# A change to a kernel

A Trainium2 kernel in raw Bass. Each change is traced through the code before it is run; then its result is given, and at the end why.

## The inputs

From the reference program:

~~~python
kernel_name = 'mk_seq_postln_d2_jaxref_r8_3cc907'
~~~

The reference program's inputs, by name, type and shape:

~~~text
L0_attn_x: float32 [4, 512, 128]
L0_attn_w_qkv: float32 [128, 384]
L0_attn_wo: float32 [128, 128]
L0_attn_lambda_q1: float32 [8]
L0_attn_lambda_q2: float32 [8]
L0_attn_lambda_k1: float32 [8]
L0_attn_lambda_k2: float32 [8]
L0_attn_norm_w: float32 [16, 8]
L0_ffn_w_gate: float32 [352, 128]
L0_ffn_w_up: float32 [352, 128]
L0_ffn_w_down: float32 [128, 352]
L1_attn_Wq: float32 [128, 1024]
L1_attn_bq: float32 [1024]
L1_attn_Wk: float32 [128, 256]
L1_attn_bk: float32 [256]
L1_attn_Wv: float32 [128, 256]
L1_attn_bv: float32 [256]
L1_attn_Wo: float32 [1024, 128]
L1_attn_bo: float32 [128]
L1_ffn_Wr: float32 [128, 8]
L1_ffn_br: float32 [8]
L1_ffn_ln_g: float32 [128]
L1_ffn_ln_b: float32 [128]
L1_ffn_W1: float32 [8, 128, 512]
L1_ffn_b1: float32 [8, 512]
L1_ffn_W2: float32 [8, 512, 128]
L1_ffn_b2: float32 [8, 128]
~~~

## The kernel

This version passes the check below. Parts that the changes do not touch are left out, as marked.

~~~python
from contextlib import ExitStack
import concourse.bass as bass
from concourse import mybir
ALU = mybir.AluOpType
ACT = mybir.ActivationFunctionType
AX = mybir.AxisListType.X
F32 = mybir.dt.float32
BF16 = mybir.dt.bfloat16
U32 = mybir.dt.uint32
P = 128
BATCH, T, E = 4, 512, 128
NT = T // P
A_LEAD = 13
H0, HD0 = 16, 8
NG = 8
HF = 4
NTERM = 6
Q_PART = (0, 0, 1, 1, 0, 2)
K_PART = (0, 1, 0, 1, 2, 0)
M_ROW = NTERM * 16
LAMBDA_INIT = 0.8
RMS_EPS = 1e-6
FF0 = 352
FCH = (128, 128, 96)
QB = 16
NQ, NKV, D1 = 16, 4, 64
WID = (512, 384, 256, 128)
POFF = (0, 512, 1024, 896)
PW = 1280
A1_BANK = (4, 5, 7)
NE, FF1 = 8, 512
LN_EPS = 1e-5
NEG = -1e30
EXPONENT = 0x7F800000
QK_ORDER = (8, 0, 1, 9, 10, 11, 2, 3, 4, 5, 6, 7)
QK_EARLY = 3
A1_FIRST = {3: (0, 3), 4: (3, 6), 5: (6, 9), 6: (9, 12), 7: (12, 16)}
KEYS_AFTER = {3: (0, 1, 2, 5, 6, 7), 4: (3, 4)}
A1_TILES = ((0, 6), (6, 11), (11, 16), (16, 16), (16, 16))
NORMS = ("norm1", "experts", "att0", "ffn0", "moe")
TURNS = ("router", "experts", "ffn0", "att1")
EXPERTS = ((0, 1, 2), (3, 4), (5, 6), (7, 8))
def counts(names, first):
    return {name: i + 1 for i, name in enumerate(n for n in names if not (first and n in ("norm1", "router", "experts", "moe")))}
def build(nc, x, w_qkv, wo, lq1, lq2, lk1, lk2, norm_w, w_gate, w_up, w_down,
# ... lines 46 to 48 left out
    parts_dram = nc.dram_tensor("qk_parts", (2, 3, P, T), BF16, kind="Internal").ap()
    with ExitStack() as ctx:
        def sb(name, shape, dt=F32):
            return ctx.enter_context(nc.sbuf_tensor(name, shape, dt))
        row_signals = []
        def sem(name):
            return ctx.enter_context(nc.semaphore(name))
        def sig(name):
            row_signals.append(sem(name))
            return row_signals[-1]
        cst = sb("cst", [P, P + HF + 1 + NE])
        ident, jmask = cst[:, 0:P], cst[:, P:P + HF]
        rot_sign, rank = cst[:, P + HF:P + HF + 1], cst[:, P + HF + 1:]
        bmask = sb("bmask", [P, 3, P], BF16)
        identb, mask_qk, mask_kq = bmask[:, 0], bmask[:, 1], bmask[:, 2]
        rope_sb = sb("rope_sb", [P, 2, T])
        ones3 = sb("ones3", [P, P], BF16)
        eps = sb("eps", [P, 2])
# ... lines 67 to 88 left out
        XN = sb("XN", [P, NT, E])
        XP = sb("XP", [P, NT, E])
        xnT = sb("xnT", [P, T])
        X = sb("X", [P, NT, E])
        Z = sb("Z", [P, NT, E])
# ... lines 94 to 97 left out
        KPAD = sb("KPAD", [P, NG * HF * T], BF16)
        PROB = sb("PROB", [P, 2 * 4 * PW])
        SH = sb("SH", [P, 6144])
        kpad = KPAD[:, :].rearrange("p (g j n) -> p g j n", g=NG, j=HF)
        prob0 = PROB[:, 0:2 * HF * 2 * T].rearrange("p (s j k n) -> p s j k n", s=2, j=HF, k=2)
        prob1 = PROB[:, :].rearrange("p (s h n) -> p s h n", s=2, h=4)
# ... lines 104 to 109 left out
        mx = sb("mx", [P, 2, 16])
        mrem = sb("mrem", [P, 16])
        mparts = sb("mparts", [P, 2, 48], BF16)
        mrow = sb("mrow", [48, P], BF16)
# ... lines 114 to 118 left out
        on = SH2[:, 2432:2944].rearrange("p (d h q) -> p d h q", h=H0, q=NT)
# ... lines 120 to 123 left out
        qa, qn = (PROB[:, 4352 + 1408 * i:4352 + 1408 * (i + 1)] for i in range(2))
        w_in = PROB[:, 0:1120]
        wk_in = PROB[:, 7168:7424]
        masks_in = PROB[:, 7424:7680]
        lam_in = PROB[:, 7680:7712].rearrange("p (a n) -> p a n", a=4)
        xq = PROB[:, 8576:9088].rearrange("p (t n) -> p t n", t=NT)
        k1 = KPAD[:, 0:8192].bitcast(F32).rearrange("p (g h n) -> p g h n", g=NKV, h=2)
        qT = SH2[:, :].rearrange("p (c n) -> p c n", c=8)
        oT = qT
        ropeT = SH[:, 4096:6144].rearrange("p (s u n) -> p s u n", s=2, u=2)
        v1 = KPAD[:, 8192:10240].bitcast(F32).rearrange("p (t n) -> p t n", t=NT)
        m1row = sb("m1row", [P, 2, 4 * T], BF16)
        lsum = sb("lsum", [P, 2, 2, 16])
        hE = KPAD[:, 0:8192].bitcast(F32).rearrange("p (s f n) -> p s f n", s=2, f=4)
        ohT = KPAD[0:NE, 10240:11264].bitcast(F32)
# ... lines 139 to 141 left out
        ps = ctx.enter_context(nc.psum_tensor("ps", [P, 8, 512], F32))
# ... lines 143 to 149 left out
        setup_pool = sem("setup_pool")
# ... lines 151 to 154 left out
        max1_in = sig("max1_in")
# ... lines 156 to 164 left out
        kst_edge = sig("kst_edge")
        v0_ready = sig("v0_ready")
        keys_ready = sig("keys_ready")
        k1_zero = sig("k1_zero")
        s0_ready = sig("s0_ready")
        exp0_done = sig("exp0_done")
        a0_ready = sig("a0_ready")
        max0_done = sig("max0_done")
        mparts_ready = sig("mparts_ready")
# ... lines 174 to 194 left out
        rope_ready = sig("rope_ready")
        qk_ready = sig("qk_ready")
# ... lines 197 to 199 left out
        a1_ready = sig("a1_ready")
        max1_done = sig("max1_done")
        sum1_done = sig("sum1_done")
# ... lines 203 to 221 left out
        row_ended = ctx.enter_context(nc.semaphore("row_ended"))
        row_opened = [ctx.enter_context(nc.semaphore(f"row_opened_{e}")) for e in ("pool", "dve", "act", "pe")]
        n_loads, lam_ready, quantised = [0, 0, 0], [0], [0]
        block = ctx.enter_context(nc.Block())
        def bcast(row, n):
            return bass.AP(tensor=row.tensor, offset=row.offset, ap=[[0, P], [1, n]])
        @block.sync
        def _(sp):
            ffn_loads = [(masks_in, const[:, P:3 * P]), (w_in[:, 768:1120], w_down)]
            for i, w in enumerate((w_gate, w_up)):
                ffn_loads.append((w_in[:, 384 * i:384 * i + 256].rearrange("p (c n) -> p c n", c=2),
                                  w[0:256, :].rearrange("(c p) n -> p c n", p=P)))
# ... lines 234 to 259 left out
            def fetch(row):
                sp.dma_start(XN[:, :, :], x_rows[bass.ds(row, 1)].rearrange("a p t e -> (a p) t e")).then_inc(x_in, 16)
            def store_parts():
                for c in range(2):
                    sp.wait_ge(parts_ready, c + 1)
                    sp.dma_start(parts_dram[c].rearrange("s p n -> p s n"), split[:, c]).then_inc(parts_out, 16)
                sp.wait_ge(parts_out, 32)
            def load_terms():
                for c, (dst, part) in enumerate(((kst, K_PART), (qst, Q_PART))):
                    for t in range(NTERM):
                        src = parts_dram[1 - c, part[t]].rearrange("(g r) n -> r g n", g=NG)
                        sp.dma_start(dst[16 * t:16 * t + 16], src).then_inc(terms_in, 16)
            def give_out(row, n):
                sp.wait_ge(ln_done, n)
                sp.dma_start(out_rows[bass.ds(row, 1)].rearrange("a p t e -> (a p) t e"), XP[:, :, :]).then_inc(row_out, 16)
# ... lines 275 to 277 left out
            def clear(signals):
                for signal in signals:
                    sp.sem_clear(signal)
            def open_row():
                sp.wait_ge(row_ended, len(row_opened))
                sp.sem_clear(row_ended)
                clear(late)
                for opened in row_opened:
                    sp.sem_inc(opened, 1)
            def body(row, first, last):
                norm = counts(NORMS, first)
                for g in range(NG):
                    sp.wait_ge(mrow_ready, g + 1)
                    sp.dma_start(qst[M_ROW:M_ROW + 12, g, :], mrow[:, :]).then_inc(max0_in, 16)
                    sp.wait_ge(max0_in, 16 * (g + 1))
                if not last:
                    sp.wait_ge(ln_done, norm["att0"])
                    fetch(row + 1)
                for g in range(NKV):
                    sp.wait_ge(mrow_ready, NG + g + 1)
                    sp.dma_start(m1row[0:3, g % 2, :], mrow[:, :]).then_inc(max1_in, 16)
                    sp.wait_ge(max1_in, 16 * (g + 1))
                    if g == 1 and not last:
                        store_parts()
                        load_terms()
                clear(early)
                if not first:
                    give_out(row - 1, norm["moe"])
                    sp.wait_ge(row_out, 16)
                if not last:
                    sp.wait_ge(terms_in, 16 * 2 * NTERM)
                open_row()
            for dst, src in ((cst[:, 0:P], const[:, 0:P]), (cst[:, P:], const[:, 3 * P:]), (wqkv_sb[:, :], w_qkv)):
                sp.dma_start(dst, src).then_inc(first_in, 16)
            fetch(0)
            sp.wait_ge(setup_pool, 2)
            for dst, src in ffn_loads:
                sp.dma_start(dst, src, allow_slow_non_contiguous=True).then_inc(ffn_in, 16)
            for dst, src in qk_loads:
                sp.dma_start(dst, src, allow_slow_non_contiguous=True).then_inc(qk_in, 16)
            n_loads[:] = [len(ffn_loads), len(qk_loads), len(loads)]
            store_parts()
            load_terms()
            for dst, src in loads:
                sp.dma_start(dst, src, allow_slow_non_contiguous=True).then_inc(weights_in, 16)
            sp.wait_ge(terms_in, 16 * 2 * NTERM)
            sp.wait_ge(row_ended, len(row_opened))
            clear(early)
            open_row()
# ... lines 327 to 330 left out
            give_out(BATCH - 1, 3)
            sp.wait_ge(row_out, 16)
        @block.gpsimd
        def _(pool):
            for i in range(2):
                pool.memset(w_in[96:128, 384 * i + 256:384 * i + 384], 0.0).then_inc(setup_pool, 1)
            pool.wait_ge(setup_pool, 2)
            pool.memset(v0[:, :, :, :], 0.0).then_inc(setup_pool, 1)
            pool.memset(ones3[:, :], 0.0).then_inc(setup_pool, 1)
            pool.memset(eps[:, 0:1], LN_EPS).then_inc(setup_pool, 1)
            pool.memset(eps[:, 1:2], RMS_EPS).then_inc(setup_pool, 1)
            pool.wait_ge(setup_pool, 6)
            pool.memset(v0[:, :, :, HD0:HD0 + 1], 1.0).then_inc(setup_pool, 1)
            pool.memset(ones3[0:3, :], 1.0).then_inc(setup_pool, 1)
            pool.wait_ge(setup_pool, 8)
            def next_row(done, n):
                pool.wait_ge(done, n)
                pool.sem_inc(row_ended, 1)
                pool.wait_ge(row_opened[0], 1)
                pool.sem_clear(row_opened[0])
                own[0] = 0
            own = [0]
            def step(ins):
                ins.then_inc(pool_order, 1)
                own[0] += 1
            def settle():
                pool.wait_ge(pool_order, own[0])
            def split_next(of_):
                for c in of_:
                    pool.wait_ge(rem_ready, c + 1)
                    step(pool.tensor_copy(split[:, c, 1], rem[:, c]))
                    settle()
                    pool.tensor_tensor(split[:, c, 2], rem[:, c], split[:, c, 1], ALU.subtract).then_inc(parts_ready, 1)
            def clear_terms():
                pool.wait_ge(parts_ready, 2)
                pool.wait_ge(parts_out, 32)
                step(pool.memset(kst[96:128], 0.0))
                settle()
                pool.memset(kst[M_ROW:M_ROW + 12], 1.0).then_inc(kst_edge, 1)
                step(pool.memset(qst[96:128], 0.0))
                settle()
                pool.wait_ge(kst_edge, 1)
            def body(first, last):
                def max_parts(i, mdone, upto):
                    pool.wait_ge(mdone, upto)
                    if i:
                        pool.wait_ge(mparts_ready, i)
                    if i >= 2:
                        pool.wait_ge(mtp_ready, i - 1)
                    m = mx[:, i % 2]
                    if i >= NG:
                        pool.wait_ge(lse_ready, i - NG + 1)
                        step(pool.tensor_tensor(lsum[:, i % 2, 0], m, lsum[:, i % 2, 1], ALU.subtract))
                        settle()
                        m = lsum[:, i % 2, 0]
                    part = [mparts[:, i % 2, 16 * s:16 * s + 16] for s in range(3)]
                    step(pool.tensor_copy(part[0], m))
                    settle()
                    step(pool.tensor_tensor(mrem[:, :], m, part[0], ALU.subtract))
                    settle()
                    step(pool.tensor_copy(part[1], mrem[:, :]))
                    settle()
                    pool.tensor_tensor(part[2], mrem[:, :], part[1], ALU.subtract).then_inc(mparts_ready, 1)
                for g in range(NG):
                    max_parts(g, max0_done, 16 * (g + 1))
                if first:
                    pool.wait_ge(mparts_ready, NG)
                    pool.memset(m1row[:, :, :], 0.0).then_inc(setup_pool, 1)
                    pool.wait_ge(setup_pool, 9)
                pool.wait_ge(rope_ready, 1)
                step(pool.memset(k1[0:64, :, 1], 0.0))
                settle()
                pool.memset(k1[64:128, :, 0], 0.0).then_inc(k1_zero, 1)
                pool.wait_ge(k1_zero, 1)
                if not last:
                    split_next((0,))
                for g in range(NKV):
                    max_parts(NG + g, max1_done, 16 * (g + 1))
                    if not last and g == 0:
                        pool.wait_ge(mparts_ready, NG + 1)
                        split_next((1,))
                    if not last and g == 2:
                        pool.wait_ge(mparts_ready, NG + 3)
                        clear_terms()
                next_row(mparts_ready, NG + NKV)
# ... lines 416 to 423 left out
        def _(dve):
            def next_row(done, n):
                dve.wait_ge(done, n)
                dve.sem_inc(row_ended, 1)
                dve.wait_ge(row_opened[1], 1)
                dve.sem_clear(row_opened[1])
                own[0] = 0
            own = [0]
            def step(ins):
                ins.then_inc(dve_order, 1)
                own[0] += 1
            def settle():
                dve.wait_ge(dve_order, own[0])
            def rest_of_next(of_, bank=6):
                for c in of_:
                    dve.wait_ge(hi_ready, c + 1)
                    dve.tensor_tensor(rem[:, c], ps[:, bank, :], split[:, c, 0], ALU.subtract).then_inc(rem_ready, 1)
            def values_of_next():
                dve.wait_ge(proj0, 3)
                dve.tensor_copy(v0[:, :, :, 0:HD0], ps[:, 6, :].rearrange("p (t h d) -> p t h d", t=NT, h=H0)).then_inc(v0_ready, 1)
            def keys_of_next(groups):
                dve.wait_ge(terms_in, 16 * 2 * NTERM)
                dve.wait_ge(kst_edge, 1)
                for g in groups:
                    for j in range(HF):
                        dve.tensor_scalar(kpad[:, g, j, :], kst[:, g], jmask[:, j:j + 1], None, ALU.mult).then_inc(keys_ready, 1)
            n_setup = [0]
            def setup(ins):
                ins.then_inc(setup_dve, 1)
                n_setup[0] += 1
            def settle_setup():
                dve.wait_ge(setup_dve, n_setup[0])
            def quantise(src, n, step, settle):
                nb = n // QB
                blk = lambda t: t.rearrange("p (b q) -> p b q", q=QB)
# ... lines 459 to 468 left out
                step(dve.tensor_tensor(a, a, c, ALU.add)); settle()
                step(dve.tensor_tensor(a, a, c, ALU.subtract)); settle()
                step(dve.tensor_tensor(blk(a), blk(a), wide(s), ALU.mult))
            dve.wait_ge(setup_pool, 8)
            dve.wait_ge(first_in, 48)
            rest_of_next((0,))
            rest_of_next((1,), 7)
            values_of_next()
            dve.wait_ge(ffn_in, 16 * n_loads[0])
            setup(dve.tensor_copy(bmask[:, 0], ident))
            setup(dve.tensor_copy(bmask[:, 1:3], masks_in.rearrange("p (a n) -> p a n", a=2)))
            for i in range(2):
                setup(dve.tensor_tensor(lam_w[:, i], lam_in[:, 2 * i], lam_in[:, 2 * i + 1], ALU.mult))
            settle_setup()
# ... lines 483 to 512 left out
            def centre(src):
                for t in range(NT):
                    step(dve.bn_stats(bn[:, t], src[:, t]))
                settle()
                for t in range(NT):
                    ins = dve.bn_aggr(mv[:, t], bn[:, t])
                    if t < NT - 1:
                        step(ins)
                ins.then_inc(var_ready, 1)
            def scale(n, src, dst):
                dve.wait_ge(std_ready, n)
                step(dve.reciprocal(st[:, 1], st[:, 0])); settle()
                for t in range(NT):
                    ins = dve.tensor_scalar(dst[:, t], src[:, t], mv[:, t, 0:1], st[:, 1, t:t + 1], ALU.subtract, ALU.mult)
                    if t < NT - 1:
                        step(ins)
                ins.then_inc(ln_done, 1)
            def layer_norm(n, x_, base, dst, extra=()):
                step(dve.tensor_tensor(Z[:, :, :], x_[:, :, :], base, ALU.add)); settle()
                for e in extra:
                    step(dve.tensor_tensor(Z[:, :, :], Z[:, :, :], e, ALU.add)); settle()
                centre(Z)
                scale(n, Z, dst)
            L, EX, IS, OH, OG = (rt[:, i] for i in range(5))
            top, se, gate, mw = (rs1[:, i] for i in range(4))
            def turn_router():
                dve.wait_ge(tpose_x, 1)
                dve.tensor_copy(xT[:, :], ps[:, 4, :]).then_inc(xT_ready, 1)
                centre(XP)
            def router_top():
                dve.wait_ge(logits_ready, 1)
                step(dve.tensor_tensor(L, ps[:, 5, 0:NT * NE].rearrange("p (t n) -> p t n", t=NT), every(br_sb[:, :]), ALU.add)); settle()
                step(dve.tensor_reduce(top, L, AX, ALU.max)); settle()
                step(dve.tensor_tensor(IS, L, each(top), ALU.is_equal))
                dve.tensor_tensor(OG, L, each(top), ALU.subtract).then_inc(lc_ready, 1); settle()
                step(dve.tensor_tensor(IS, IS, every(rank), ALU.mult)); settle()
                step(dve.tensor_reduce(mw, IS, AX, ALU.max)); settle()
                step(dve.tensor_tensor(OH, IS, each(mw), ALU.is_equal)); settle()
            def router_gate():
                dve.wait_ge(le_ready, 1)
                step(dve.tensor_reduce(se, EX, AX, ALU.add)); settle()
                step(dve.reciprocal(gate, se)); settle()
                dve.tensor_tensor(OG, OH, each(gate), ALU.mult).then_inc(oh_ready, 1)
            def experts_input():
                dve.wait_ge(tpose_x, 2)
                dve.tensor_scalar(xnT[:, :], ps[:, 3, :], lng[:, 0:1], lng[:, 1:2], ALU.mult, ALU.add).then_inc(xT_ready, 1)
                dve.wait_ge(ohT_ps, 1)
                dve.tensor_copy(ohT, ps[0:NE, 5, :]).then_inc(ohT_ready, 1)
# ... lines 561 to 575 left out
            def sum_experts():
                dve.wait_ge(bias2_ready, 1)
                step(dve.tensor_tensor(Z[:, :, :], XP[:, :, :], tiles(2), ALU.add)); settle()
                dve.tensor_tensor(Z[:, :, :], Z[:, :, :], acc, ALU.add).then_inc(moe_sum, 1)
                dve.wait_ge(moe_sum, 1)
            def sum_att1():
                dve.tensor_tensor(Z[:, :, :], X[:, :, :], tiles(6), ALU.add).then_inc(att1_sum, 1)
                dve.wait_ge(att1_sum, 1)
            def body(first, last):
# ... lines 585 to 671 left out
                for i in range(2):
                    dve.wait_ge(proj1, 1 + i)
                    dve.tensor_tensor(v1[:, 2 * i:2 * i + 2], ps[:, 4 + i, :].rearrange("p (t n) -> p t n", t=2),
                                           bvw, ALU.add).then_inc(v1_ready, 1)
                def rope_products(i):
                    c = QK_ORDER[i]
                    dve.wait_ge(proj1, 2 + i + 1)
                    if i >= 2:
                        dve.wait_ge(qk_ready, i - 1)
                    for u in range(2):
                        dve.scalar_tensor_tensor(ropeT[:, i % 2, u], ps[:, 2 * (i % 2) + u, :], bqk[:, u, c:c + 1],
                                                      rope_sb[:, u], ALU.add, ALU.mult).then_inc(rope_ready, 1)
                def rope_sum(i):
                    d = QK_ORDER[i]
                    dve.wait_ge(rope_ready, 2 * (i + 1))
                    a, r = ropeT[:, i % 2, 0], ropeT[:, i % 2, 1]
                    if d < 8:
                        dve.tensor_tensor(qT[:, d], a, r, ALU.add).then_inc(qk_ready, 1)
                    else:
                        g = d - 8
                        step(dve.tensor_tensor(k1[0:64, g, 0], a[0:64], r[0:64], ALU.add))
                        settle()
                        dve.tensor_tensor(k1[64:128, g, 1], a[64:128], r[64:128], ALU.add).then_inc(qk_ready, 1)
                def keep_o1(i):
                    dve.wait_ge(av1_done, i + 1)
                    dve.tensor_copy(oT[:, i], ps[:, 6, :]).then_inc(oT_ready, 1)
                def maxima(ga, lo=0, hi=16):
                    if ga >= 1:
                        dve.wait_ge(mparts_ready, NG + ga - 1)
                    else:
                        dve.wait_ge(mparts_ready, NG)
                    for i in range(lo, hi):
                        r = 16 * ga + i
                        dve.wait_ge(a1_ready, r + 1)
                        w = P * (i % 4 + 1)
                        dve.tensor_reduce(mx[:, ga % 2, i:i + 1], ps[:, A1_BANK[r % 3], 0:w], AX, ALU.max,
                                               negate=True).then_inc(max1_done, 1)
                for i in range(9):
                    if i >= QK_EARLY:
# ... lines 711 to 722 left out
                for s in range(NKV + 1):
                    if s < NKV:
                        dve.wait_ge(mtp_ready, NG + s + 1)
                        if s == 0:
                            dve.wait_ge(max0_in, 16 * NG)
                        else:
                            dve.wait_ge(max1_in, 16 * s)
                        dve.tensor_copy(mrow[:, :], ps[:, 4, :].bitcast(BF16)[0:48, 0:P]).then_inc(mrow_ready, 1)
                    if s == 0:
                        for i in range(9, 12):
# ... lines 733 to 779 left out
        def _(act):
            def next_row(done, n):
                act.wait_ge(done, n)
                act.sem_inc(row_ended, 1)
                act.wait_ge(row_opened[2], 1)
                act.sem_clear(row_opened[2])
            def turn_next(bank):
                act.wait_ge(tpose_n, 1)
                act.copy(xnT[:, :], ps[:, bank, :]).then_inc(xTn_ready, 1)
            def high_of_next(c, bank=6):
                act.wait_ge(proj0, c + 1)
                act.copy(split[:, c, 0], ps[:, bank, :]).then_inc(hi_ready, 1)
            def std(n):
                act.wait_ge(var_ready, n)
                act.activation(st[:, 0], mv[:, :, 1], ACT.Sqrt, bias=eps[:, 0:1]).then_inc(std_ready, 1)
            def router_exp():
                act.wait_ge(lc_ready, 1)
                act.activation(EX, OG, ACT.Exp).then_inc(le_ready, 1)
            EX, OG = rt[:, 1], rt[:, 4]
            def hidden(steps):
                for e in steps:
                    if e == NE:
                        continue
                    for f in range(4):
                        act.wait_ge(up_ready, 4 * e + f + 1)
                        if e >= 2:
                            act.wait_ge(down_ready, e - 1)
                        act.activation(hE[:, e % 2, f], ps[:, f % 2, :], ACT.Relu, bias=b1_sb[:, e, f:f + 1]).then_inc(relu_done, 1)
            def body(first, last):
                norm, turn = counts(NORMS, first), counts(TURNS, first)
                def copy_xT(n):
                    act.wait_ge(tpose_x, n)
                    act.copy(xT[:, :], ps[:, 7, :]).then_inc(xT_ready, 1)
                def keep_o(g):
                    act.wait_ge(av0_done, 2 * (g + 1))
                    act.wait_ge(o0_tp, g)
                    act.copy(osb, ps[:, 6, :]).then_inc(o0_out, 1)
# ... lines 817 to 868 left out
                for s in range(-1, NKV):
                    for c in range(5):
                        if s + 1 < NKV:
                            for i in range(*A1_TILES[c]):
                                r = 16 * (s + 1) + i
                                act.wait_ge(max1_done, r + 1)
                                if i == 0 and s >= 1:
                                    act.wait_ge(mparts_ready, NG + s)
                                if r == 12 and not last:
                                    high_of_next(1)
                                tile = ps[:, A1_BANK[r % 3], 0:P * (i % 4 + 1)]
                                act.activation(tile, tile, ACT.Exp, bias=mx[:, (s + 1) % 2, i:i + 1],
                                               accum_out=lsum[:, (s + 1) % 2, 0, i:i + 1]).then_inc(sum1_done, 1)
                        if s + 1 < NKV and c == 2:
                            act.wait_ge(sum1_done, 16 * (s + 2))
                            act.activation(lsum[:, (s + 1) % 2, 1], lsum[:, (s + 1) % 2, 0], ACT.Ln).then_inc(lse_ready, 1)
                        if s < 0:
                            continue
# ... lines 887 to 889 left out
                            act.wait_ge(av1_done, 2 * (s - 1))
                        src = ps[:, 2 * (q % 2):2 * (q % 2) + 2, :]
                        if c < 4:
                            dst = prob1[:, s % 2, c, 0:1024].rearrange("p (k n) -> p k n", k=2)
                        else:
                            dst, src = prob1[:, s % 2, :, 1024:PW], src.rearrange("p k (h n) -> p (k h) n", h=2)
                        act.activation(dst, src, ACT.Exp).then_inc(exp1_done, 1)
                next_row(exp1_done, 5 * NKV)
            turn_next(7)
            high_of_next(0)
            high_of_next(1, 7)
            act.wait_ge(setup_dve, lam_ready[0])
            act.activation(lam_s[:, 2:4], lam_s[:, 0:2], ACT.Exp).then_inc(setup_act, 1)
            for i in range(3):
                act.wait_ge(setup_pe, i + 1)
# ... lines 905 to 921 left out
        def _(pe):
            def next_row(done, n):
                pe.wait_ge(done, n)
                pe.sem_inc(row_ended, 1)
                pe.wait_ge(row_opened[3], 1)
                pe.sem_clear(row_opened[3])
            def turn_next(bank):
                pe.wait_ge(x_in, 16)
                for t in range(NT):
                    ins = pe.transpose(ps[:, bank, P * t:P * (t + 1)], XN[:, t, :], ident)
                ins.then_inc(tpose_n, 1)
            def project_next(c, bank=6):
                if c == 0:
                    pe.wait_ge(xTn_ready, 1)
                elif bank == 6:
                    pe.wait_ge(rem_ready, 1)
                pe.matmul(ps[:, bank, :], wqkv_sb[:, c * E:(c + 1) * E], xnT[:, :], start=True, stop=True).then_inc(proj0, 1)
            def project_v_next(n):
                pe.wait_ge(rem_ready, n)
                for t in range(NT):
                    ins = pe.matmul(ps[:, 6, P * t:P * (t + 1)], xnT[:, P * t:P * (t + 1)], wqkv_sb[:, 2 * E:], start=True, stop=True)
                ins.then_inc(proj0, 1)
            def transpose_tiles(src, bank=7):
                for t in range(NT):
                    ins = pe.transpose(ps[:, bank, P * t:P * (t + 1)], src[:, t, :], ident)
                ins.then_inc(tpose_x, 1)
            def logits():
                pe.wait_ge(xT_ready, 1)
                for t in range(NT):
                    ins = pe.matmul(ps[:, 5, NE * t:NE * (t + 1)], xT[:, P * t:P * (t + 1)], wr_sb[:, :], start=True, stop=True)
                ins.then_inc(logits_ready, 1)
            def turn_experts_input():
                pe.wait_ge(ln_done, 2)
                transpose_tiles(Z, 3)
                pe.wait_ge(oh_ready, 1)
                for t in range(NT):
                    ins = pe.transpose(ps[0:NE, 5, P * t:P * (t + 1)], rt[:, 4, t], ident)
                ins.then_inc(ohT_ps, 1)
                pe.wait_ge(xT_ready, 2)
# ... lines 961 to 979 left out
            def experts_bias():
                pe.wait_ge(ohT_ready, 1)
                pe.wait_ge(comb_done, NT * (NE - 1))
                for t in range(NT):
                    ins = pe.matmul(ps[:, 2, P * t:P * (t + 1)], ohT[:, P * t:P * (t + 1)], b2_sb[:, :], start=True, stop=True)
                ins.then_inc(bias2_ready, 1)
            def body(first, last):
# ... lines 987 to 1092 left out
                def project_qk(i):
                    c = QK_ORDER[i]
                    if i >= 2:
                        pe.wait_ge(rope_ready, 2 * (i - 1))
                    for u in range(2):
                        w = wq_sb[:, u, P * c:P * (c + 1)] if c < 8 else wk_sb[:, u, c - 8].rearrange("p a d -> p (a d)")
                        ins = pe.matmul(ps[:, 2 * (i % 2) + u, :], w, xT[:, :], start=True, stop=True)
                    ins.then_inc(proj1, 1)
                def scores1(g, h, kt, dst):
                    lo = P * kt
                    pe.matmul(dst, k1[:, g, h % 2, lo:lo + P], qT[:, 2 * g + h // 2, lo:], start=True, stop=False)
                    pe.matmul(dst[:, 0:P], identb, mask_kq, start=False, stop=False)
                    return pe.matmul(dst, ones3[:, :], m1row[:, g % 2, T * h + lo:T * (h + 1)], start=False, stop=True)
                def maxima1(g, i):
                    r, h, qt = 16 * g + i, i // 4, i % 4
                    w = P * (qt + 1)
                    if r >= 3:
                        pe.wait_ge(sum1_done, r - 2)
                    if r % 16 == 0:
                        pe.wait_ge(qk_ready, (QK_EARLY, 8, 10, 12)[g])
                        if g >= 1:
                            pe.wait_ge(mrow_ready, NG + g)
                    dst = ps[:, A1_BANK[r % 3], 0:w]
                    pe.matmul(dst, qT[:, 2 * g + h // 2, P * qt:P * (qt + 1)], k1[:, g, h % 2, 0:w], start=True, stop=False)
                    pe.matmul(dst[:, w - P:w], identb, mask_qk, start=False, stop=True).then_inc(a1_ready, 1)
                def values1(s, p_):
                    pe.wait_ge(exp1_done, 5 * (s + 1))
                    pe.wait_ge(oT_ready, 2 * s + p_)
                    for kt in range(4):
                        for h in range(2):
                            ins = pe.matmul(ps[64 * h:64 * h + 64, 6, P * kt:T], v1[:, kt, D1 * s:D1 * (s + 1)],
                                            prob1[:, s % 2, 2 * p_ + h, POFF[kt]:POFF[kt] + WID[kt]],
                                            start=(kt == 0), stop=(kt == 3))
                    ins.then_inc(av1_done, 1)
                for i in range(9):
# ... lines 1128 to 1134 left out
                            project_next(1)
                    if i in A1_FIRST:
                        if i == QK_EARLY:
                            pe.wait_ge(k1_zero, 1)
                            pe.wait_ge(v1_ready, 2)
                        for tile in range(*A1_FIRST[i]):
                            maxima1(0, tile)
                for s in range(NKV + 1):
                    if s < NKV:
                        pe.wait_ge(mparts_ready, NG + s + 1)
                        pe.transpose(ps[:, 4, :].bitcast(BF16)[0:48, 0:P], mparts[:, (NG + s) % 2], identb).then_inc(mtp_ready, 1)
                    if s == 0:
                        for i in range(9, 12):
                            project_qk(i)
                            if not last and i == 9:
                                project_v_next(2)
                        pe.wait_ge(rope_ready, 24)
                        if not last:
                            pe.wait_ge(v0_ready, 1)
                    if s >= 2:
                        values1(s - 2, 1)
                    if s < NKV:
                        pe.wait_ge(max1_in, 16 * (s + 1))
                    for c in range(5):
                        if s < NKV:
                            q = 5 * s + c
                            if q >= 2:
                                pe.wait_ge(exp1_done, q - 1)
                            b0 = 2 * (q % 2)
                            if c < 4:
                                scores1(s, c, 0, ps[:, b0, :])
                                scores1(s, c, 1, ps[:, b0 + 1, 0:384])
                                ins = scores1(s, c, 3, ps[:, b0 + 1, 384:512])
                            else:
                                for h in range(4):
                                    ins = scores1(s, h, 2, ps[:, b0 + h // 2, 256 * (h % 2):256 * (h % 2) + 256])
                            ins.then_inc(s1_ready, 1)
                        if s + 1 < NKV:
                            for i in range(*A1_TILES[c]):
                                maxima1(s + 1, i)
                        if s >= 1 and c == 2:
                            values1(s - 1, 0)
# ... lines 1177 to 1210 left out
_INS = ["L0_attn_x", "L0_attn_w_qkv", "L0_attn_wo", "L0_attn_lambda_q1", "L0_attn_lambda_q2", "L0_attn_lambda_k1",
# ... lines 1212 to 1216 left out
    const = np.zeros((P, 3 * P + HF + 1 + NE), np.float32)
# ... lines 1218 to 1220 left out
    half = np.where(p < M_ROW, p % 16 // 4, (p - M_ROW) % 4)
# ... lines 1222 to 1227 left out
def kernel(**inputs):
# ... lines 1229 to 1234 left out
    const, rope = shape_constants(_np)
    given = [(name, _np.ascontiguousarray(inputs[name])) for name in _INS] + [("const", const), ("rope", rope)]
    for name, a in given:
        arrays[f"in_{name}_dram"] = a
        args.append(nc.dram_tensor(f"in_{name}_dram", a.shape, _mybir.dt.from_np(a.dtype), kind="ExternalInput").ap())
    args.append(nc.dram_tensor("out_0_dram", (BATCH, T, E), F32, kind="ExternalOutput").ap())
# ... lines 1241 to 1244 left out
~~~

## The check

Each version is built for the chip and then run in the instruction-level simulator with its race detector on. The run must end, and the outputs must be finite and agree with the reference within bounds. A version can fail by a data race, a semaphore race, a deadlock, NaN or inf, wrong values, a read of memory that it has not written, or a refusal by the build. The simulator fills memory that was never written with NaN and refuses most reads of bytes that still belong to an earlier tile.

## Change 1, to the kernel above

~~~diff
--- before.py
+++ after.py
@@ -34,9 +34,14 @@
 EXPONENT = 0x7F800000
 QK_ORDER = (8, 0, 1, 9, 10, 11, 2, 3, 4, 5, 6, 7)
 QK_EARLY = 3
-A1_FIRST = {3: (0, 3), 4: (3, 6), 5: (6, 9), 6: (9, 12), 7: (12, 16)}
+A1_FIRST = {3: (0, 4), 4: (4, 6), 5: (6, 10), 6: (10, 12), 7: (12, 16)}
 KEYS_AFTER = {3: (0, 1, 2, 5, 6, 7), 4: (3, 4)}
-A1_TILES = ((0, 6), (6, 11), (11, 16), (16, 16), (16, 16))
+A1_TILES = ((0, 6), (6, 12), (12, 16), (16, 16), (16, 16))
+def a1_tile(i):
+    return i // 8, i % 8 // 2, i % 2
+def a1_column(i):
+    pair, qt, half = a1_tile(i)
+    return 8 * half + 4 * pair + qt
 NORMS = ("norm1", "experts", "att0", "ffn0", "moe")
 TURNS = ("router", "experts", "ffn0", "att1")
 EXPERTS = ((0, 1, 2), (3, 4), (5, 6), (7, 8))
@@ -59,8 +64,8 @@
         cst = sb("cst", [P, P + HF + 1 + NE])
         ident, jmask = cst[:, 0:P], cst[:, P:P + HF]
         rot_sign, rank = cst[:, P + HF:P + HF + 1], cst[:, P + HF + 1:]
-        bmask = sb("bmask", [P, 3, P], BF16)
-        identb, mask_qk, mask_kq = bmask[:, 0], bmask[:, 1], bmask[:, 2]
+        identb = sb("identb", [P, P], BF16)[:, :]
+        pick = sb("pick", [P, 2, 3, P], BF16)
         rope_sb = sb("rope_sb", [P, 2, T])
         ones3 = sb("ones3", [P, P], BF16)
         eps = sb("eps", [P, 2])
@@ -124,15 +129,15 @@
         qa, qn = (PROB[:, 4352 + 1408 * i:4352 + 1408 * (i + 1)] for i in range(2))
         w_in = PROB[:, 0:1120]
         wk_in = PROB[:, 7168:7424]
-        masks_in = PROB[:, 7424:7680]
+        masks_in = PROB[:, 7712:8480].rearrange("p (a m n) -> p a m n", a=2, m=3)
         lam_in = PROB[:, 7680:7712].rearrange("p (a n) -> p a n", a=4)
         xq = PROB[:, 8576:9088].rearrange("p (t n) -> p t n", t=NT)
-        k1 = KPAD[:, 0:8192].bitcast(F32).rearrange("p (g h n) -> p g h n", g=NKV, h=2)
+        k1 = KPAD[:, 4096:8192].bitcast(F32).rearrange("p (g n) -> p g n", g=NKV)
         qT = SH2[:, :].rearrange("p (c n) -> p c n", c=8)
         oT = qT
         ropeT = SH[:, 4096:6144].rearrange("p (s u n) -> p s u n", s=2, u=2)
         v1 = KPAD[:, 8192:10240].bitcast(F32).rearrange("p (t n) -> p t n", t=NT)
-        m1row = sb("m1row", [P, 2, 4 * T], BF16)
+        m1row = sb("m1row", [P, 2, 2 * T], BF16)
         lsum = sb("lsum", [P, 2, 2, 16])
         hE = KPAD[:, 0:8192].bitcast(F32).rearrange("p (s f n) -> p s f n", s=2, f=4)
         ohT = KPAD[0:NE, 10240:11264].bitcast(F32)
@@ -165,7 +170,6 @@
         kst_edge = sig("kst_edge")
         v0_ready = sig("v0_ready")
         keys_ready = sig("keys_ready")
-        k1_zero = sig("k1_zero")
         s0_ready = sig("s0_ready")
         exp0_done = sig("exp0_done")
         a0_ready = sig("a0_ready")
@@ -227,7 +231,10 @@
             return bass.AP(tensor=row.tensor, offset=row.offset, ap=[[0, P], [1, n]])
         @block.sync
         def _(sp):
-            ffn_loads = [(masks_in, const[:, P:3 * P]), (w_in[:, 768:1120], w_down)]
+            ffn_loads = [(w_in[:, 768:1120], w_down)]
+            for half in range(2):
+                for a in range(2):
+                    ffn_loads.append((masks_in[64 * half:64 * half + 64, a].rearrange("p m n -> p (m n)"), const[64 * a:64 * a + 64, 0:3 * P]))
             for i, w in enumerate((w_gate, w_up)):
                 ffn_loads.append((w_in[:, 384 * i:384 * i + 256].rearrange("p (c n) -> p c n", c=2),
                                   w[0:256, :].rearrange("(c p) n -> p c n", p=P)))
@@ -295,8 +302,9 @@
                     fetch(row + 1)
                 for g in range(NKV):
                     sp.wait_ge(mrow_ready, NG + g + 1)
-                    sp.dma_start(m1row[0:3, g % 2, :], mrow[:, :]).then_inc(max1_in, 16)
-                    sp.wait_ge(max1_in, 16 * (g + 1))
+                    for half in range(2):
+                        sp.dma_start(m1row[64 * half:64 * half + 3, g % 2, :], mrow[24 * half:24 * half + 24, :]).then_inc(max1_in, 16)
+                    sp.wait_ge(max1_in, 32 * (g + 1))
                     if g == 1 and not last:
                         store_parts()
                         load_terms()
@@ -341,8 +349,10 @@
             pool.memset(eps[:, 1:2], RMS_EPS).then_inc(setup_pool, 1)
             pool.wait_ge(setup_pool, 6)
             pool.memset(v0[:, :, :, HD0:HD0 + 1], 1.0).then_inc(setup_pool, 1)
-            pool.memset(ones3[0:3, :], 1.0).then_inc(setup_pool, 1)
-            pool.wait_ge(setup_pool, 8)
+            for half in range(2):
+                pool.wait_ge(setup_pool, 7 + half)
+                pool.memset(ones3[64 * half:64 * half + 3, :], 1.0).then_inc(setup_pool, 1)
+            pool.wait_ge(setup_pool, 9)
             def next_row(done, n):
                 pool.wait_ge(done, n)
                 pool.sem_inc(row_ended, 1)
@@ -377,31 +387,29 @@
                         pool.wait_ge(mparts_ready, i)
                     if i >= 2:
                         pool.wait_ge(mtp_ready, i - 1)
-                    m = mx[:, i % 2]
+                    m, left = mx[:, i % 2], mrem[:, :]
+                    part = [mparts[:, i % 2, 16 * s:16 * s + 16] for s in range(3)]
                     if i >= NG:
                         pool.wait_ge(lse_ready, i - NG + 1)
                         step(pool.tensor_tensor(lsum[:, i % 2, 0], m, lsum[:, i % 2, 1], ALU.subtract))
                         settle()
-                        m = lsum[:, i % 2, 0]
-                    part = [mparts[:, i % 2, 16 * s:16 * s + 16] for s in range(3)]
+                        halves = lambda t: t.rearrange("p (a c) -> p a c", a=2)
+                        m, left = halves(lsum[:, i % 2, 0]), halves(mrem[:, :])
+                        rows_of = mparts[:, i % 2].rearrange("p (a s c) -> p s a c", a=2, s=3)
+                        part = [rows_of[:, s] for s in range(3)]
                     step(pool.tensor_copy(part[0], m))
                     settle()
-                    step(pool.tensor_tensor(mrem[:, :], m, part[0], ALU.subtract))
+                    step(pool.tensor_tensor(left, m, part[0], ALU.subtract))
                     settle()
-                    step(pool.tensor_copy(part[1], mrem[:, :]))
+                    step(pool.tensor_copy(part[1], left))
                     settle()
-                    pool.tensor_tensor(part[2], mrem[:, :], part[1], ALU.subtract).then_inc(mparts_ready, 1)
+                    pool.tensor_tensor(part[2], left, part[1], ALU.subtract).then_inc(mparts_ready, 1)
                 for g in range(NG):
                     max_parts(g, max0_done, 16 * (g + 1))
                 if first:
                     pool.wait_ge(mparts_ready, NG)
                     pool.memset(m1row[:, :, :], 0.0).then_inc(setup_pool, 1)
-                    pool.wait_ge(setup_pool, 9)
-                pool.wait_ge(rope_ready, 1)
-                step(pool.memset(k1[0:64, :, 1], 0.0))
-                settle()
-                pool.memset(k1[64:128, :, 0], 0.0).then_inc(k1_zero, 1)
-                pool.wait_ge(k1_zero, 1)
+                    pool.wait_ge(setup_pool, 10)
                 if not last:
                     split_next((0,))
                 for g in range(NKV):
@@ -469,14 +477,14 @@
                 step(dve.tensor_tensor(a, a, c, ALU.add)); settle()
                 step(dve.tensor_tensor(a, a, c, ALU.subtract)); settle()
                 step(dve.tensor_tensor(blk(a), blk(a), wide(s), ALU.mult))
-            dve.wait_ge(setup_pool, 8)
+            dve.wait_ge(setup_pool, 9)
             dve.wait_ge(first_in, 48)
             rest_of_next((0,))
             rest_of_next((1,), 7)
             values_of_next()
             dve.wait_ge(ffn_in, 16 * n_loads[0])
-            setup(dve.tensor_copy(bmask[:, 0], ident))
-            setup(dve.tensor_copy(bmask[:, 1:3], masks_in.rearrange("p (a n) -> p a n", a=2)))
+            setup(dve.tensor_copy(identb, ident))
+            setup(dve.tensor_copy(pick[:, :, :, :], masks_in))
             for i in range(2):
                 setup(dve.tensor_tensor(lam_w[:, i], lam_in[:, 2 * i], lam_in[:, 2 * i + 1], ALU.mult))
             settle_setup()
@@ -688,10 +696,7 @@
                     if d < 8:
                         dve.tensor_tensor(qT[:, d], a, r, ALU.add).then_inc(qk_ready, 1)
                     else:
-                        g = d - 8
-                        step(dve.tensor_tensor(k1[0:64, g, 0], a[0:64], r[0:64], ALU.add))
-                        settle()
-                        dve.tensor_tensor(k1[64:128, g, 1], a[64:128], r[64:128], ALU.add).then_inc(qk_ready, 1)
+                        dve.tensor_tensor(k1[:, d - 8], a, r, ALU.add).then_inc(qk_ready, 1)
                 def keep_o1(i):
                     dve.wait_ge(av1_done, i + 1)
                     dve.tensor_copy(oT[:, i], ps[:, 6, :]).then_inc(oT_ready, 1)
@@ -703,8 +708,8 @@
                     for i in range(lo, hi):
                         r = 16 * ga + i
                         dve.wait_ge(a1_ready, r + 1)
-                        w = P * (i % 4 + 1)
-                        dve.tensor_reduce(mx[:, ga % 2, i:i + 1], ps[:, A1_BANK[r % 3], 0:w], AX, ALU.max,
+                        w, col = P * (a1_tile(i)[1] + 1), a1_column(i)
+                        dve.tensor_reduce(mx[:, ga % 2, col:col + 1], ps[:, A1_BANK[r % 3], 0:w], AX, ALU.max,
                                                negate=True).then_inc(max1_done, 1)
                 for i in range(9):
                     if i >= QK_EARLY:
@@ -726,7 +731,7 @@
                         if s == 0:
                             dve.wait_ge(max0_in, 16 * NG)
                         else:
-                            dve.wait_ge(max1_in, 16 * s)
+                            dve.wait_ge(max1_in, 32 * s)
                         dve.tensor_copy(mrow[:, :], ps[:, 4, :].bitcast(BF16)[0:48, 0:P]).then_inc(mrow_ready, 1)
                     if s == 0:
                         for i in range(9, 12):
@@ -876,9 +881,9 @@
                                     act.wait_ge(mparts_ready, NG + s)
                                 if r == 12 and not last:
                                     high_of_next(1)
-                                tile = ps[:, A1_BANK[r % 3], 0:P * (i % 4 + 1)]
-                                act.activation(tile, tile, ACT.Exp, bias=mx[:, (s + 1) % 2, i:i + 1],
-                                               accum_out=lsum[:, (s + 1) % 2, 0, i:i + 1]).then_inc(sum1_done, 1)
+                                tile, col = ps[:, A1_BANK[r % 3], 0:P * (a1_tile(i)[1] + 1)], a1_column(i)
+                                act.activation(tile, tile, ACT.Exp, bias=mx[:, (s + 1) % 2, col:col + 1],
+                                               accum_out=lsum[:, (s + 1) % 2, 0, col:col + 1]).then_inc(sum1_done, 1)
                         if s + 1 < NKV and c == 2:
                             act.wait_ge(sum1_done, 16 * (s + 2))
                             act.activation(lsum[:, (s + 1) % 2, 1], lsum[:, (s + 1) % 2, 0], ACT.Ln).then_inc(lse_ready, 1)
@@ -890,9 +895,11 @@
                             act.wait_ge(av1_done, 2 * (s - 1))
                         src = ps[:, 2 * (q % 2):2 * (q % 2) + 2, :]
                         if c < 4:
-                            dst = prob1[:, s % 2, c, 0:1024].rearrange("p (k n) -> p k n", k=2)
+                            pair, e = c // 2, c % 2
+                            dst = prob1[:, s % 2, 2 * pair:2 * pair + 2, T * e:T * e + T]
                         else:
-                            dst, src = prob1[:, s % 2, :, 1024:PW], src.rearrange("p k (h n) -> p (k h) n", h=2)
+                            dst = prob1[:, s % 2, :, 1024:PW].rearrange("p (a k) n -> p k a n", a=2)
+                            src = src.rearrange("p k (a n) -> p k a n", a=2)
                         act.activation(dst, src, ACT.Exp).then_inc(exp1_done, 1)
                 next_row(exp1_done, 5 * NKV)
             turn_next(7)
@@ -1098,23 +1105,36 @@
                         w = wq_sb[:, u, P * c:P * (c + 1)] if c < 8 else wk_sb[:, u, c - 8].rearrange("p a d -> p (a d)")
                         ins = pe.matmul(ps[:, 2 * (i % 2) + u, :], w, xT[:, :], start=True, stop=True)
                     ins.then_inc(proj1, 1)
-                def scores1(g, h, kt, dst):
-                    lo = P * kt
-                    pe.matmul(dst, k1[:, g, h % 2, lo:lo + P], qT[:, 2 * g + h // 2, lo:], start=True, stop=False)
-                    pe.matmul(dst[:, 0:P], identb, mask_kq, start=False, stop=False)
-                    return pe.matmul(dst, ones3[:, :], m1row[:, g % 2, T * h + lo:T * (h + 1)], start=False, stop=True)
+                half = lambda i: slice(64 * i, 64 * i + 64)
+                def scores1(g, pair, kt, bank, at):
+                    lo, n = P * kt, T - P * kt
+                    dst = [ps[:, bank + i, at:at + n] for i in range(2)]
+                    for i in range(2):
+                        pe.matmul(dst[i], k1[half(i), g, lo:lo + P], qT[half(i), 2 * g + pair, lo:], start=True, stop=False)
+                    for a in range(2):
+                        for i in range(2):
+                            pe.matmul(dst[i][:, 0:P], pick[half(i), a, 0], pick[half(i), a, 2], start=False, stop=False)
+                    for i in range(2):
+                        ins = pe.matmul(dst[i], ones3[half(i), :], m1row[half(i), g % 2, T * pair + lo:T * (pair + 1)], start=False, stop=True)
+                    return ins
                 def maxima1(g, i):
-                    r, h, qt = 16 * g + i, i // 4, i % 4
+                    pair, qt, _ = a1_tile(i)
                     w = P * (qt + 1)
-                    if r >= 3:
-                        pe.wait_ge(sum1_done, r - 2)
-                    if r % 16 == 0:
+                    if i == 0:
                         pe.wait_ge(qk_ready, (QK_EARLY, 8, 10, 12)[g])
                         if g >= 1:
                             pe.wait_ge(mrow_ready, NG + g)
-                    dst = ps[:, A1_BANK[r % 3], 0:w]
-                    pe.matmul(dst, qT[:, 2 * g + h // 2, P * qt:P * (qt + 1)], k1[:, g, h % 2, 0:w], start=True, stop=False)
-                    pe.matmul(dst[:, w - P:w], identb, mask_qk, start=False, stop=True).then_inc(a1_ready, 1)
+                    dst = []
+                    for r in (16 * g + i, 16 * g + i + 1):
+                        if r >= 3:
+                            pe.wait_ge(sum1_done, r - 2)
+                        dst.append(ps[:, A1_BANK[r % 3], 0:w])
+                        pe.matmul(dst[-1], qT[half(r % 2), 2 * g + pair, P * qt:P * (qt + 1)], k1[half(r % 2), g, 0:w], start=True, stop=False)
+                    for a in range(2):
+                        for u in range(2):
+                            ins = pe.matmul(dst[u][:, w - P:w], pick[half(u), a, 0], pick[half(u), a, 1], start=False, stop=(a == 1))
+                            if a == 1:
+                                ins.then_inc(a1_ready, 1)
                 def values1(s, p_):
                     pe.wait_ge(exp1_done, 5 * (s + 1))
                     pe.wait_ge(oT_ready, 2 * s + p_)
@@ -1135,9 +1155,8 @@
                             project_next(1)
                     if i in A1_FIRST:
                         if i == QK_EARLY:
-                            pe.wait_ge(k1_zero, 1)
                             pe.wait_ge(v1_ready, 2)
-                        for tile in range(*A1_FIRST[i]):
+                        for tile in range(*A1_FIRST[i], 2):
                             maxima1(0, tile)
                 for s in range(NKV + 1):
                     if s < NKV:
@@ -1154,7 +1173,7 @@
                     if s >= 2:
                         values1(s - 2, 1)
                     if s < NKV:
-                        pe.wait_ge(max1_in, 16 * (s + 1))
+                        pe.wait_ge(max1_in, 32 * (s + 1))
                     for c in range(5):
                         if s < NKV:
                             q = 5 * s + c
@@ -1162,15 +1181,17 @@
                                 pe.wait_ge(exp1_done, q - 1)
                             b0 = 2 * (q % 2)
                             if c < 4:
-                                scores1(s, c, 0, ps[:, b0, :])
-                                scores1(s, c, 1, ps[:, b0 + 1, 0:384])
-                                ins = scores1(s, c, 3, ps[:, b0 + 1, 384:512])
+                                if c % 2 == 0:
+                                    ins = scores1(s, c // 2, 0, b0, 0)
+                                else:
+                                    scores1(s, c // 2, 1, b0, 0)
+                                    ins = scores1(s, c // 2, 3, b0, 384)
                             else:
-                                for h in range(4):
-                                    ins = scores1(s, h, 2, ps[:, b0 + h // 2, 256 * (h % 2):256 * (h % 2) + 256])
+                                for pair in range(2):
+                                    ins = scores1(s, pair, 2, b0, 256 * pair)
                             ins.then_inc(s1_ready, 1)
                         if s + 1 < NKV:
-                            for i in range(*A1_TILES[c]):
+                            for i in range(*A1_TILES[c], 2):
                                 maxima1(s + 1, i)
                         if s >= 1 and c == 2:
                             values1(s - 1, 0)
~~~

### Trace

1. The hunks in order:
 - `A1_FIRST` and `A1_TILES` get even bounds; `a1_tile` and `a1_column` are added.
 - `bmask` becomes `identb` and `pick` [P,2,3,P].
 - `masks_in` moves to PROB 7712:8480; `k1` shrinks to KPAD 4096:8192; `m1row` halves.
 - `k1_zero` goes.
 - The mask load becomes four DMAs.
 - Two `m1row` DMAs run per group, so `max1_in` steps by 32.
 - `ones3` gets a second block at partition 64; `setup_pool` totals rise by one.
 - `max_parts` reorders parts as (half, term, column); the `k1` memsets go.
 - DVE waits 9, fills `identb` and `pick`, writes `k1` in one op, and reduces into `col`.
 - ACT uses `col` and new `prob1` views.
 - PE works on 64-partition halves in `scores1` and `maxima1`; callers step by 2.

2. Tile numbering. `a1_tile(i)` gives pair i//8, qt i%8//2, half i%2. Tile 0 is (0,0,0), tile 9 is (1,0,1), tile 15 is (1,3,1). Columns are 0, 12 and 15. The map 8*half+4*pair+qt covers 0..15 once. DVE, ACT bias and ACT `accum_out` all use `col`; PE's half is r%2, equal to i%2 because 16g is even. Widths are 128*(qt+1) everywhere. The numbering agrees.

3. Do the row terms reach the right place? For i >= NG, "p (a s c) -> p s a c" places term s of column 8a+c at 24a+8s+c. `mrow[24 * half:24 * half + 24, :]` therefore holds three terms of eight 128-wide rows, and the DMA to `m1row[64 * half:64 * half + 3, g % 2, :]` is 24*128 = 3*1024 elements. Row s then has 128*(4*pair+qt) = T*pair+128*qt, which is what `T * pair + lo:T * (pair + 1)` reads. The `left` view of `mrem` uses the same split. For i < NG, the layout stays 16*s, as the 12-row loads of `qst` need. Correct.

4. `max1_in` counts: after group g the SP waits 32(g+1), both DMAs in full. PE waits 32(s+1), and DVE waits 32*s before overwriting `mrow`. The Trainium skill says only the full count means all data landed; each wait here is the full total of everything issued so far, and the next pair is issued only afterwards. No partial count can satisfy a wait.

5. `setup_pool`: 2, then four memsets to 6, v0 ones to 7, then halves to 8 and 9. Each wait equals the total so far. The `m1row` memset makes 10, awaited before the pool emits part NG+1, and that part leads through PE and DVE to the SP's DMA. `ones3` outside rows 0..2 and 64..66 is zeroed by the memset awaited at 6. Both K=64 products therefore see defined zeros in `ones3` and `m1row`.

6. Masks. `masks_in[64*half+k, a]` receives const row 64a+k, columns ident, mask_qk, mask_kq. Summing `pick[half,a,0].T @ pick[half,a,1]` over a gives sum over all 128 rows of ident times mask, the full mask. All 128 partitions of both a blocks are loaded before `ffn_in` reaches 16*n_loads[0], which is the new list length. PROB 7712:8480 begins at the end of `lam_in` (7712) and ends below `xq` (8576); no overlap with `wk_in` or `qn` (ends 7168). SBUF changes by +1024 for the masks and -4096 for `m1row`, so space shrinks.

7. `k1` aliasing. KPAD 4096:8192 bf16 is 2048 floats, 4 groups of 512. A kpad group is 2048 bf16, so kpad 2 covers k1 groups 0 and 1, kpad 3 covers k1 2 and 3. `KEYS_AFTER` writes kpad 2 at 3 and kpad 3 at 4. Previously k1 group g lay on kpad g, so writing at key 3 required groups 0 to 2 finished and group 3 alive; now kpad 0, 1 and 2 touch only k1 0 and 1. That is weaker than the old demand. `v1` begins at 8192, untouched.

8. Removed `k1_zero`. Is something else carried by it? It ordered pool zeroing before PE reads; no zeros are read now, because each half multiplies only its own 64 partitions. DVE's k1 write follows `proj1`, issued on PE after the layer-0 kpad reads; the removed pool memset itself waited only `rope_ready` 1, which derives from the same `proj1`. PE reads wait `qk_ready` 3, 8, 10, 12; keys 8, 9, 10, 11 sit at positions 0, 3, 4, 5 and 8... the last correction: `QK_ORDER` is (8,0,1,9,10,11,...), so all keys arrive by count 6, and queries 2,3 by 8, 4,5 by 10, 6,7 by 12. Covered. The pool's lost `rope_ready` wait leaves `split_next` gated by `rem_ready`.

9. Banks of the halves. The Trainium skill warns that different row tiles must not write one bank at once. In `scores1`, half i always writes bank+i. In `maxima1`, r and r+1 give different entries of (4,5,7). Tile r+3 reuses tile r's bank with the other half, but waits `sum1_done` r+1, after ACT has finished the tile. Within a bank, groups of one half are sequential: kt 1 at 0:384 completes before kt 3 starts at 384:512, so the latter's clearing of written-bits hurts nothing. For c=4, pair 0 then pair 1 are also sequential.

10. Signals. In `maxima1` the a=1 matmuls signal r, then r+1. In `scores1` only the last half signals `s1_ready`. The Trainium skill states that matmuls of different tiles complete in program order, so one increment on the last is sound.

11. Could pairs deadlock? At g=0, tile 3 now issues at i=3 and needs `sum1_done` 1, hence DVE's maximum of tile 0 and ACT's exp. Before, three tiles fitted the three banks at i=3 without that wait. The DVE order around i=3 and 4 is left out (part of body), so whether DVE takes tile 0 before awaiting the next projection is not visible. In the printed group loop: s=0, c=0 issues tiles 0..5; tile 5 needs tile 2's exp, and ACT runs tiles 0..5 before exp of the scores. c=1 gives 6..11, c=2 12..15; both engines share `A1_TILES`. No cycle there. Tile 15 needs the exp of tile 12, as it did before.

12. ACT views. For c=1, pair 0 and e=1, banks 0 and 1 of the slot hold heads 0 and 1, columns 0:384 for kt 1 and 384:512 for kt 3, written to 512:1024; `POFF` has kt 1 at 512 and kt 3 at 896. For c=4, src is k,a,n with head 2a+k, and dst "(a k) n -> k a n" matches at 1024. Three free dimensions suit the engine's 4-D operands.

13. Legality: halves start at partitions 0 and 64, both legal row-tile starts; operands pair the same half. `k1[:, d - 8]` with `a`, `r` starts all at partition 0. Pool ops touch SBUF only. A left-out use of `mask_qk` or `k1_zero` cannot be settled here.

14. Weighing: no printed line fails. The riskiest new access is the two row tiles writing PSUM together, closed by `ps[:, bank + i, at:at + n]` and the distinct `A1_BANK` entries. Residual doubt is tile 3 at i=3 against the unprinted DVE order. The forecast is a pass.

Verdict before the run: it passes the check (chance of passing: 80 in 100).

### Result

The version passed the check. It also gave the right result on a Trainium2 chip.

## Why change 1 passed

A near version failed with a data race:

~~~text
RaceCondition: Serialization hazard (Pool instruction with Q7 core 4 writing SBUF partitions 64-79 then Pool instruction with Q7 core 0 writing SBUF partitions 64-79): the earlier instruction is Pool instruction #11 and engine Pool is only synchronized with Pool instructions through #10 when the current instruction issues; two Q7 cores both reading, or both writing, the same 16 SBUF partitions at the same time can corrupt data and hang the Pool engine (seen on trn2 hardware). Make the Pool engine wait for the earlier instruction's completion before it issues the current one.
Earlier instruction:
[cut]
~~~

From that version to this one:

~~~diff
--- before.py
+++ after.py
@@ -351,4 +351,5 @@
             pool.memset(v0[:, :, :, HD0:HD0 + 1], 1.0).then_inc(setup_pool, 1)
             for half in range(2):
+                pool.wait_ge(setup_pool, 7 + half)
                 pool.memset(ones3[64 * half:64 * half + 3, :], 1.0).then_inc(setup_pool, 1)
             pool.wait_ge(setup_pool, 9)
~~~

The easiest place to break is the Pool setup. The old kernel wrote `ones3[0:3, :]` just after `v0[:, :, :, HD0:HD0 + 1]`. Both operands start at partition 0, so the same core served the same partitions, and no wait was needed between them.

The new second block, `ones3[64 * half:64 * half + 3, :]` with `half` 1, starts at partition 64. The message counts cores from an operand's start, so core 0 writes partitions 64-79 there. The start-0 `v0` memset uses core 4 for them. Without a wait the two may write at once, which is what the message reports. It cuts off the earlier instruction; that this is the `v0` memset is likely.

`pool.wait_ge(setup_pool, 7 + half)` prevents it: the first pass waits for 7, the finished `v0` memset, and the second for 8, the first `ones3` block. That these are different bytes does not help, because the rule concerns cores and their 16 partitions. The rule comes from the message; the Trainium skill's GPSIMD page agrees that consecutive Pool instructions are no barrier between cores.

The other new risk, two row tiles in one PSUM bank, is avoided within a pair by `bank + i` and by distinct `A1_BANK` entries, and between tile r and tile r+3, which reuses its bank with the other half, by the `sum1_done` wait.

The trace in hindsight. The forecast was right. Step 9 closed the PSUM row-tile risk. Step 5 counted the waits at 7, 8 and 9 correctly but only as totals, and never asked which cores serve an operand starting at partition 64. Step 13 noted only that Pool ops touch SBUF.

Step 8's "positions 0, 3, 4, 5 and 8" is false: the four keys sit at positions 0, 3, 4 and 5, and position 8 holds query 4.

Steps 8, 11 and 13 rested partly on left-out lines: the order against the layer-0 reads, the DVE order around `i` = 3, and unseen uses of removed names. The pass settles for this build and run that tile 3 does not deadlock and that no removed name was still needed.

To carry over. When a Pool operand gains a start partition other than 0, check that it waits for any earlier unfinished Pool instruction whose different cores serve the same 16 partitions, both reading or both writing, even where the bytes differ.
